# A change to a kernel

A Trainium2 kernel in raw Bass. Each change is traced through the code before it is run; then its result is given, and at the end why.

## The inputs

The reference program's inputs, by name, type and shape:

~~~text
x: float32 [8, 224, 512]
ctx_1024: float32 [8, 750, 512]
L0_attn_Wq: float32 [512, 512]
L0_attn_Wk: float32 [512, 512]
L0_attn_Wv: float32 [512, 512]
L0_attn_Wo: float32 [512, 512]
L0_attn_G1: float32 [512, 32]
L0_attn_G2: float32 [32, 512]
L0_attn_gamma: float32 [512]
L0_attn_beta: float32 [512]
L0_attn_theta: float32 [16, 1, 32]
L0_xattn_w_q: float32 [512, 512]
L0_xattn_w_kv: float32 [512, 1024]
L0_xattn_w_proj: float32 [512, 512]
L0_xattn_w_rel: float32 [1, 16]
L0_ffn_w_gate: float32 [2048, 512]
L0_ffn_w_up: float32 [2048, 512]
L0_ffn_w_down: float32 [512, 2048]
~~~

## The kernel

This version passes the check below. Parts that the changes do not touch are left out, as marked.

~~~python
import math
from contextlib import ExitStack
import concourse.bass as bass
from concourse import mybir
F32 = mybir.dt.float32
F32R = mybir.dt.float32r
BF16 = mybir.dt.bfloat16
I32 = mybir.dt.int32
ALU = mybir.AluOpType
ACT = mybir.ActivationFunctionType
AX = mybir.AxisListType
P = 128
D = 512
KT = D // P
HD = 32
HG = P // HD
NG = D // P
H = HG * NG
NT = 2
EPS = 1e-5
DMA = 16
MAGIC = 12582912.0
class BankUses:
    def __init__(self, start, order):
        self.start, self.order = start, order
    def after(self, name):
        return self.start + self.order.index(name) + 1
def wait_count(eng, sem, value):
    if not (isinstance(value, int) and value <= 0):
        eng.wait_ge(sem, value)
def wait_apart(eng, sem, value, passed):
    eng.wait_ge(sem, value)
    eng.sem_inc(passed, 1)
def products(nc, out, left, right, chunks, first=True, last=True):
    terms = [(i, j, c) for c in chunks for i, j in ((0, 0), (0, 1), (1, 0))]
    for n, (i, j, c) in enumerate(terms):
        ins = nc.tensor.matmul(out, left(i, c), right(j, c), start=first and n == 0,
                               stop=last and n == len(terms) - 1)
    return ins
def self_attention(nc, sems, x, Wq, Wk, Wv, Wo, G1, G2, gamma, beta, theta, x1, ffn_weights, w_abs):
    B, N, _ = x.shape
    T = N // NT
    FW = math.prod(ffn_weights[0].shape) // (B * P)
    TRI = N + T
    with ExitStack() as ctx:
        sb = lambda name, shape, dt=F32: ctx.enter_context(nc.sbuf_tensor("sa_" + name, shape, dt))
        ps = lambda name, shape: ctx.enter_context(nc.psum_tensor("sa_" + name, shape, F32))
        sem = lambda name: sems.enter_context(nc.semaphore("sa_" + name))
        ident = sb("ident", [P, P])
        ones = sb("ones", [P, P])
        mask = sb("mask", [T, TRI])
        rows = sb("rows", [P, 4 * NT, D])
        w_raw = rows[:].rearrange("p (a k) n -> p a k n", a=2)
        y, x_res, x_sum, o = (rows[0:T, NT * n:NT * (n + 1)] for n in range(4))
        w_hi = sb("w_hi", [P, 4, KT, D], F32R)
        w_lo = sb("w_lo", [P, 4, KT, D], F32R)
        g1_raw = sb("g1_raw", [P, KT, HD])
        g1 = sb("g1", [P, 2, KT, P], F32R)
        g2_raw = sb("g2_raw", [P, D])
        g2 = sb("g2", [P, D], F32R)
# ... lines 61 to 65 left out
        cs = sb("cs", [P, 2, NG, N])
        eps_half = sb("eps_half", [T, 2])
        x_raw = sb("x_raw", [T, NT, D])
        xn = sb("xn", [T, NT, D])
        x_st = sb("x_st", [T, NT, 6])
        x_mv = sb("x_mv", [T, NT, 2])
        x_ve = sb("x_ve", [T, NT])
        x_rs = sb("x_rs", [T, NT])
        xT_hi = sb("xT_hi", [P, KT, N], F32R)
        xT_lo = sb("xT_lo", [P, KT, N], F32R)
# ... lines 76 to 85 stand in the diff
        sg = sb("sg", [T, NT, D])
        y_st = sb("y_st", [T, NT, 6])
        y_mv = sb("y_mv", [T, NT, 2])
        y_ve = sb("y_ve", [T, NT])
# ... lines 90 to 99 stand in the diff
        w_split_hi, w_split_lo = sem("w_split_hi"), sem("w_split_lo")
        g_split = sem("g_split")
# ... lines 102 to 133 stand in the diff
            def load_x(b):
                if not (isinstance(b, int) and b == 0):
                    sp.wait_ge(xn_ready, NT * b)
                sp.dma_start(x_raw[:], x_rows[b]).then_inc(x_in, DMA)
            def load_residual(b):
                if not (isinstance(b, int) and b == 0):
# ... lines 140 to 142 left out
            def load_ffn_parts(b):
                if not (isinstance(b, int) and b == 0):
                    sp.wait_ge(fw_summed, 3 * b)
                for n, part in enumerate(fw_parts):
                    rows = part.shape[1] // P
                    sp.dma_start(fw[:, n].rearrange("p (a k) -> p a k", a=rows),
                                 part[b].rearrange("(p a) k -> p a k", a=rows)).then_inc(fw_in, DMA)
# ... lines 150 to 152 left out
            for n, w in enumerate((Wq, Wk, Wv, Wo)):
# ... lines 154 to 156 left out
                if n == 0:
                    sp.dma_start(g1_raw[:], G1.rearrange("(k p) n -> p k n", p=P)).then_inc(small_in, DMA)
                    for r in range(HG):
                        sp.dma_start(g2_raw[HD * r:HD * (r + 1), :], G2).then_inc(small_in, DMA)
# ... lines 161 to 163 left out
            with sp.Fori(0, B - 1) as b:
                load_x(b + 1)
                load_residual(b)
                load_ffn_parts(b)
            load_residual(B - 1)
            load_ffn_parts(B - 1)
        @block.gpsimd
        def _(pool):
# ... lines 172 to 181 stand in the diff
                nc.gpsimd.affine_select(out=mask[:, c:c + T], in_=mask[:, c:c + T], compare_op=ALU.is_ge, fill=0.0,
                                        base=0, pattern=[[1, T]], channel_multiplier=-1).then_inc(const_made, 1)
            def rstd(b, mv, ve, rs, ready, veps, done, eps=EPS):
                wait_apart(pool, ready, NT * (b + 1), pool_passed)
                nc.gpsimd.tensor_scalar(ve[:], mv[:, :, 1], eps, None, ALU.add).then_inc(veps, 1)
                pool.wait_ge(veps, b + 1)
                nc.gpsimd.tensor_tensor(rs[:], ve[:], eps_half[:], ALU.pow).then_inc(done, 1)
            def finish(b):
                pool.wait_ge(res_in, DMA * (b + 1))
                pool.wait_ge(o_ready, NT * b)
                for t in range(NT):
                    add = nc.gpsimd.tensor_tensor(x_sum[:, t], x_res[:, t], beta_b[:], ALU.add)
                add.then_inc(beta_added, 1)
                rstd(b, y_mv, y_ve, y_rs, y_meanvar, y_veps, y_rstd, 4 * EPS)
                pool.wait_ge(o_ready, NT * (b + 1))
                pool.dma_start(x1_rows[b], o).then_inc(stored, DMA)
            def add_sums(b):
                pool.wait_ge(fw_summed, 3 * (b + 1))
                wait_count(pool, fw_added, b)
# ... lines 201 to 260 stand in the diff
            act.wait_ge(table_step, 8)
# ... lines 262 to 284 stand in the diff
            def statistics(b):
                dve.wait_ge(x_in, DMA * (b + 1))
                for t in range(NT):
                    V.bn_stats(x_st[:, t], x_raw[:, t]).then_inc(x_stats, 1)
            def mean_and_variance(b):
                wait_apart(dve, x_stats, NT * (b + 1), dve_passed)
                for t in range(NT):
                    V.bn_aggr(x_mv[:, t], x_st[:, t]).then_inc(x_meanvar, 1)
            def normalise(b):
                dve.wait_ge(x_meanvar, NT * (b + 1))
                dve.wait_ge(x_rstd, b + 1)
# ... lines 296 to 335 stand in the diff
                    V.bn_stats(y_st[:, t], y[:, t]).then_inc(y_stats, 1)
            def centre_output(b):
                wait_apart(dve, y_stats, NT * (b + 1), dve_passed)
                for t in range(NT):
                    V.bn_aggr(y_mv[:, t], y_st[:, t]).then_inc(y_meanvar, 1)
                for t in range(NT):
                    dve.wait_ge(y_meanvar, NT * b + t + 1)
                    V.scalar_tensor_tensor(out=y[:, t], in0=y[:, t], scalar=y_mv[:, t, 0:1], in1=gamma_b[:],
                                           op0=ALU.subtract, op1=ALU.mult).then_inc(y_scaled, 1)
            def finish_output(b):
                dve.wait_ge(y_rstd, b + 1)
                dve.wait_ge(beta_added, b + 1)
                wait_count(dve, stored, DMA * b)
                for t in range(NT):
                    dve.wait_ge(y_scaled, NT * b + t + 1)
                    V.scalar_tensor_tensor(out=o[:, t], in0=y[:, t], scalar=y_rs[:, t:t + 1], in1=x_sum[:, t],
                                           op0=ALU.mult, op1=ALU.add).then_inc(o_ready, 1)
            def split_t(b):
# ... lines 354 to 363 stand in the diff
                for g in range(NG):
                    for c in range(2):
                        last = V.tensor_scalar(angle[:, c, g], pos[:], theta_c[:, g:g + 1], None, ALU.mult)
                last.then_inc(table_step, 1)
                dve.wait_ge(table_step, 2)
# ... lines 369 to 371 left out
                for c in range(2):
                    last = V.tensor_scalar(turns[:, c], angle[:, c], 1 / two_pi, 0.25 if c == 0 else 0.0, ALU.mult, ALU.add)
                last.then_inc(table_step, 1)
                dve.wait_ge(table_step, 3)
                V.tensor_scalar(turns[:], turns[:], MAGIC, -MAGIC, ALU.add, ALU.add).then_inc(table_step, 1)
                angle2, turns2 = (a[:].rearrange("p c g n -> p (c g n)") for a in (angle, turns))
                for n, part in enumerate((high, middle, two_pi - high - middle)):
                    dve.wait_ge(table_step, 4 + n)
                    V.scalar_tensor_tensor(out=angle2, in0=turns2, scalar=-part, in1=angle2, op0=ALU.mult,
                                           op1=ALU.add).then_inc(table_step, 1)
                dve.wait_ge(table_step, 7)
                LIMIT = 3.1415925
                V.tensor_scalar(angle[:, 0], angle[:, 0], math.pi / 2, LIMIT, ALU.add, ALU.min)
                V.tensor_scalar(angle[:, 1], angle[:, 1], -LIMIT, LIMIT, ALU.max, ALU.min).then_inc(table_step, 1)
            def split_weight(n):
                dve.wait_ge(w_split_hi, n + 1)
                V.tensor_tensor(w_lo[:, n], w_raw[:, n % 2], w_hi[:, n].bitcast(F32), ALU.subtract).then_inc(w_split_lo, 1)
            def split_gate_weights():
                dve.wait_ge(small_in, 7 * DMA)
                for k in range(KT):
                    wide = g1_raw[:, k].unsqueeze(1).broadcast_to([P, HG, HD])
                    V.tensor_copy(g1[:, 0, k].rearrange("p (r e) -> p r e", r=HG), wide)
                V.tensor_copy(g2[:], g2_raw[:]).then_inc(g_split, 1)
                dve.wait_ge(g_split, 1)
                for k in range(KT):
                    wide = g1_raw[:, k].unsqueeze(1).broadcast_to([P, HG, HD])
                    V.tensor_tensor(g1[:, 1, k].rearrange("p (r e) -> p r e", r=HG), wide,
                                    g1[:, 0, k].rearrange("p (r e) -> p r e", r=HG).bitcast(F32), ALU.subtract)
                for r in (2, 3):
# ... lines 401 to 573 stand in the diff
    T = N // NT
    KB = 125
    NK = S // KB
    SEG = S // 2 + 1
    OVER = 2 * SEG - S
    NB = NK // 2
    PARTS = 3 * HD
# ... lines 581 to 583 left out
    SCALE = HD ** -0.5
    DEN = 256
    LAST = NG - 1
    fill = {
        (0, 0): ["A:K2"], (0, 1): ["B:K2"], (0, 3): ["A:X", "B:X"],
        (1, 0): ["A:K3"], (1, 1): ["B:K3"], (1, 2): ["A:q0", "B:r0"], (1, 3): ["A:r1", "B:r2"], (1, 4): ["A:r3", "B:r4"],
        (2, 0): ["A:r5", "B:q1"], (2, 1): ["A:K0"], (2, 2): ["B:K0"], (2, 3): ["A:q2"],
        (3, 0): ["A:K1"], (3, 1): ["B:K1"], (3, 2): ["B:q3"],
# ... lines 592 to 610 left out
    def before_loop():
        return {r: BankUses(0, o[0]) for r, o in order3.items()}
    def in_loop(b):
        return {r: BankUses(len(o[0]) + len(o[1]) * b, o[1]) for r, o in order3.items()}
    def after_loop():
        return {r: BankUses(len(o[0]) + len(o[1]) * (B - 1), o[2]) for r, o in order3.items()}
    with ExitStack() as ctx:
        sb = lambda name, shape, dt=F32: ctx.enter_context(nc.sbuf_tensor("xa_" + name, shape, dt))
        ps = lambda name, shape: ctx.enter_context(nc.psum_tensor("xa_" + name, shape, F32))
        sem = lambda name: sems.enter_context(nc.semaphore("xa_" + name))
        ident = sb("ident", [P, P])
        ones = sb("ones", [P, P])
        eps_half = sb("eps_half", [T, 2])
        w_hi = sb("w_hi", [P, 4, KT, D], F32R)
        w_lo = sb("w_lo", [P, 4, KT, D], F32R)
# ... lines 626 to 636 left out
        xn = sb("xn", [T, NT, D])
        x_st = sb("x_st", [T, NT, 6])
        x_mv = sb("x_mv", [T, NT, 2])
        x_ve = sb("x_ve", [T, NT])
        x_rs = sb("x_rs", [T, NT])
        xT_hi = sb("xT_hi", [P, KT, N], F32R)
        xT_lo = sb("xT_lo", [P, KT, N], F32R)
# ... lines 644 to 646 left out
        oT_hi = sb("oT_hi", [P, NG, N], F32R)
        oT_lo = sb("oT_lo", [P, NG, N], F32R)
# ... lines 649 to 656 left out
        psO = ps("psO", [P, 512])
        psR = ps("psR", [P, 2, 512])
        bank = {"A": psR[:, 0], "B": psR[:, 1]}
        w_in = [sem("w_in0"), sem("w_in1")]
        w_split_hi, w_split_lo = sem("w_split_hi"), sem("w_split_lo")
        const_made, wr_in, bias_step, rows_in = sem("const_made"), sem("wr_in"), sem("bias_step"), sem("rows_in")
        c_in, x_in, res_in, stored = sem("c_in"), sem("x_in"), sem("res_in"), sem("stored")
        x_stats, x_meanvar, x_veps, x_rstd, xn_ready = (sem(n) for n in ("x_stats", "x_meanvar", "x_veps", "x_rstd", "xn_ready"))
        dve_passed, pool_passed, sp_passed = sem("dve_passed"), sem("pool_passed"), sem("sp_passed")
        full = {r: sem("full_" + r) for r in "AB"}
        high = {r: sem("high_" + r) for r in "AB"}
        read = {r: sem("read_" + r) for r in "AB"}
# ... lines 669 to 674 left out
        den_ready, o_ready, oT_hi_ready, oT_ready = (sem(n) for n in ("den_ready", "o_ready", "oT_hi_ready", "oT_ready"))
# ... lines 676 to 684 left out
        def _(sp):
# ... lines 686 to 689 left out
            def pack_keys(b, g, u):
                n = NG * b + g
                for r in "AB":
                    wait_apart(sp, read[r], u[r].after(f"K{g}"), sp_passed)
# ... lines 694 to 699 left out
            def pack_queries(b, pair, u):
# ... lines 701 to 704 left out
                gs = slice(2 * pair, 2 * pair + 2)
# ... lines 706 to 746 left out
        def _(pool):
# ... lines 748 to 762 left out
            def rstd(b):
                wait_apart(pool, x_meanvar, NT * (b + 1), pool_passed)
                nc.gpsimd.tensor_scalar(x_ve[:], x_mv[:, :, 1], EPS, None, ALU.add).then_inc(x_veps, 1)
                pool.wait_ge(x_veps, b + 1)
                nc.gpsimd.tensor_tensor(x_rs[:], x_ve[:], eps_half[:], ALU.pow).then_inc(x_rstd, 1)
# ... lines 768 to 860 left out
        def _(dve):
# ... lines 862 to 865 left out
            def normalise(b):
# ... lines 867 to 877 left out
            def take(name, b, u, nb):
# ... lines 879 to 883 left out
                if what[0] == "K":
                    cols = slice(seg * SEG, (seg + 1) * SEG)
                    src, hi, lo = bank[r][:, 0:SEG], k_st[:, 0, cols], k_st[:, 1, cols]
                elif what[0] == "r":
                    cols = slice(int(number) * KB, (int(number) + 1) * KB)
                    src, hi, lo = bank[r][:, 0:KT * KB].rearrange("p (k n) -> p k n", k=KT), cT_hi[:, :, cols], cT_lo[:, :, cols]
                elif what[0] == "X":
                    ks = slice(2 * seg, 2 * seg + 2)
# ... lines 892 to 908 left out
            def divide(b, s):
# ... lines 910 to 914 left out
                half = P // 2
                V.tensor_tensor(o_f[0:half], psO[0:half, 0:N], den[half:P], ALU.mult)
                V.tensor_tensor(o_f[half:P], psO[half:P, 0:N], den[0:half], ALU.mult).then_inc(o_ready, 1)
            def slot(s, b, u, last):
                n = NG * b + s
                for j in range(HG):
                    items = maxima_at[j] if maxima_in(s, last) else ()
# ... lines 922 to 1140 left out
def ternary_ffn(nc, sems, x2, w_gate, w_up, w_down, w_abs, out):
    rows = x2.shape[0] * x2.shape[1]
    TILES = rows // P
    I = w_gate.shape[0]
    CW = 512
    NC = I // CW
# ... lines 1147 to 1151 left out
    WP = WN // PARTS
    QMAX = 127.0
    TINY = 1e-5
    with ExitStack() as ctx:
        sb = lambda name, shape, dt=F32: ctx.enter_context(nc.sbuf_tensor("ff_" + name, shape, dt))
        ps = lambda name, shape, dt=F32: ctx.enter_context(nc.psum_tensor("ff_" + name, shape, dt))
        sem = lambda name: sems.enter_context(nc.semaphore("ff_" + name))
        ones = sb("ones", [P, P])
        ident = sb("ident", [P, P], BF16)
# ... lines 1161 to 1171 left out
        x_mv = sb("x_mv", [P, 2])
        x_ve = sb("x_ve", [P, 1])
        x_rs = sb("x_rs", [P, 1])
        xn = sb("xn", [P, D])
# ... lines 1176 to 1183 left out
        gate = sb("gate", [P, 2, CW])
# ... lines 1185 to 1200 left out
        const_made = sem("const_made")
# ... lines 1202 to 1206 left out
        x_stats, x_meanvar, x_veps, x_rstd, xn_ready = (sem(n) for n in ("x_stats", "x_meanvar", "x_veps", "x_rstd", "xn_ready"))
# ... lines 1208 to 1260 left out
            def rstd(i):
                wait_apart(pool, x_meanvar, i + 1, pool_passed)
                nc.gpsimd.tensor_scalar(x_ve[:], x_mv[:, 1:2], EPS, None, ALU.add).then_inc(x_veps, 1)
                pool.wait_ge(x_veps, i + 1)
                nc.gpsimd.tensor_tensor(x_rs[:], x_ve[:], eps_half[:], ALU.pow).then_inc(x_rstd, 1)
# ... lines 1266 to 1291 left out
            def silu(i, c):
                act.wait_ge(gu_full, NC * i + c + 1)
                if c == 0:
                    act.wait_ge(deq_ready, i + 1)
                if not (is_first(i) and c < 2):
                    act.wait_ge(h_ready, NC * i + c - 1)
                nc.scalar.activation(gate[:, c % 2], psG[:, c % 2], ACT.Silu, scale=deq[:, 0:1]).then_inc(gate_ready, 1)
# ... lines 1299 to 1346 left out
            def statistics(i):
                dve.wait_ge(x_in, DMA * (i + 1))
                V.bn_stats(x_st[:], x_raw[:]).then_inc(x_stats, 1)
                wait_apart(dve, x_stats, i + 1, dve_passed)
                V.bn_aggr(x_mv[:], x_st[:]).then_inc(x_meanvar, 1)
            def normalise(i):
                dve.wait_ge(x_meanvar, i + 1)
                dve.wait_ge(x_rstd, i + 1)
                V.tensor_scalar(xn[:], x_raw[:], x_mv[:, 0:1], x_rs[:], ALU.subtract, ALU.mult).then_inc(xn_ready, 1)
                dve.wait_ge(xn_ready, i + 1)
                V.tensor_reduce(x_big[:], xn[:], AX.X, ALU.max, apply_absolute_value=True).then_inc(x_big_ready, 1)
# ... lines 1358 to 1481 left out
            def turn_x(i):
                pe.wait_ge(xq_ready, i + 1)
                wait_count(pe, xq_T_ready, i)
                for k in range(KT):
                    last = M.transpose(psX[:, k * P:(k + 1) * P], xq[:, k * P:(k + 1) * P], ident[:])
                last.then_inc(xq_turned, 1)
# ... lines 1488 to 1538 left out
def decoder_layer(nc, x, context, Wq, Wk, Wv, Wo, G1, G2, gamma, beta, theta, w_q, w_kv, w_proj, w_rel,
                  w_gate, w_up, w_down, out):
    x1 = nc.dram_tensor("x1_dram", x.shape, F32, kind="Internal").ap()
    x2 = nc.dram_tensor("x2_dram", x.shape, F32, kind="Internal").ap()
# ... lines 1543 to 1568 left out
~~~

## The check

Each version is built for the chip and then run in the instruction-level simulator with its race detector on. The run must end, and the outputs must be finite and agree with the reference within bounds. A version can fail by a data race, a semaphore race, a deadlock, NaN or inf, wrong values, a read of memory that it has not written, or a refusal by the build. The simulator fills memory that was never written with NaN and refuses most reads of bytes that still belong to an earlier tile.

## Change 1, to the kernel above

~~~diff
--- before.py
+++ after.py
@@ -76,10 +76,10 @@
         sq = sb("sq", [P, 2, 2, N])
         angle = sb("angle", [P, 2, NG, N])
         turns = sb("turns", [P, 2, NG, N])
-        q_own = sb("q_own", [P, NG, 2, HG, N])
+        q_rot = sb("q_rot", [P, NG, 2, N])
         k_rot = sb("k_rot", [P, NG, 2, N])
         v = sb("v", [T, NT, D])
-        et = sb("et", [T, 4, TRI])
+        et = sb("et", [T, 2, HG, TRI])
         oT_hi = sb("oT_hi", [P, NG, N], F32R)
         oT_lo = sb("oT_lo", [P, NG, N], F32R)
         t4 = sb("t4", [P, N], F32R)
@@ -90,10 +90,10 @@
         y_rs = sb("y_rs", [T, NT])
         fw = sb("fw", [P, 3, FW])
         fw_sum = sb("fw_sum", [P, 3])
-        psA = ps("psA", [P, 2, 512])
-        psP = ps("psP", [P, 2, 512])
-        psE = ps("psE", [P, 2, 512])
-        psO = ps("psO", [P, 2, 512])
+        psR = ps("psR", [P, 3, 512])
+        psE = ps("psE", [P, HG, 512])
+        psO = ps("psO", [P, 512])
+        bank = {r: psR[:, n] for n, r in enumerate("ABC")}
         w_in = [sem("w_in0"), sem("w_in1")]
         small_in, theta_in = sem("small_in"), sem("theta_in")
         const_made = sem("const_made")
@@ -102,32 +102,40 @@
         table_step, table_sin = sem("table_step"), sem("table_sin")
         x_in, res_in = sem("x_in"), sem("res_in")
         x_stats, x_meanvar, x_veps, x_rstd, xn_ready = (sem(n) for n in ("x_stats", "x_meanvar", "x_veps", "x_rstd", "xn_ready"))
-        xT_hi_ready, xT_lo_ready = sem("xT_hi_ready"), sem("xT_lo_ready")
+        xT_hi_ready = sem("xT_hi_ready")
         sq_ready, rot_ready = sem("sq_ready"), sem("rot_ready")
         v_ready = sem("v_ready")
-        e_full, masked, et_free = sem("e_full"), sem("masked"), sem("et_free")
+        e_full, masked, attended = sem("e_full"), sem("masked"), sem("attended")
         oT_hi_ready, oT_lo_ready = sem("oT_hi_ready"), sem("oT_lo_ready")
-        t4_hi_ready, t4_lo_ready = sem("t4_hi_ready"), sem("t4_lo_ready")
-        sg_ready, y_gated, y_stats, y_meanvar, y_veps, y_rstd, y_scaled = (
-            sem(n) for n in ("sg_ready", "y_gated", "y_stats", "y_meanvar", "y_veps", "y_rstd", "y_scaled"))
+        t4_hi_ready = sem("t4_hi_ready")
+        y_gated, y_stats, y_meanvar, y_veps, y_rstd, y_scaled = (
+            sem(n) for n in ("y_gated", "y_stats", "y_meanvar", "y_veps", "y_rstd", "y_scaled"))
         beta_added, o_ready, stored = sem("beta_added"), sem("o_ready"), sem("stored")
         dve_passed, pool_passed = sem("dve_passed"), sem("pool_passed")
         fw_in, fw_summed, fw_added = sem("fw_in"), sem("fw_summed"), sem("fw_added")
-        full = {r: sem("full_" + r) for r in ("A", "P0", "P1")}
-        order = {
-            "A": (["X", "V"], ["X", "V", "Y"], ["Y"]),
-            "P0": (["QK0", "QK2", "T"], ["QK0", "QK2", "G0", "T"], ["G0"]),
-            "P1": (["QK1", "QK3"], ["QK1", "QK3", "G1"], ["G1"]),
-        }
-        def before_loop():
-            return {r: BankUses(0, o3[0]) for r, o3 in order.items()}
-        def in_loop(b):
-            return {r: BankUses(len(o3[0]) + len(o3[1]) * b, o3[1]) for r, o3 in order.items()}
-        def after_loop():
-            return {r: BankUses(len(o3[0]) + len(o3[1]) * (B - 1), o3[2]) for r, o3 in order.items()}
+        full = {r: sem("full_" + r) for r in "ABC"}
+        read = {r: sem("read_" + r) for r in "ABC"}
+        place = {"Y0": "A", "Y1": "B", "X0": "C", "X1": "A", "G0": "B", "G1": "C",
+                 "QK0": "A", "QK1": "B", "QK2": "C", "V0": "A", "QK3": "B", "V1": "C", "T": "A"}
+        phases = (["X0", "X1", "QK0", "QK1", "QK2", "V0", "QK3", "V1", "T"],
+                  ["X0", "X1", "G0", "G1", "QK0", "QK1", "QK2", "V0", "QK3", "V1", "T"],
+                  ["Y0", "Y1", "X0", "X1", "G0", "G1", "QK0", "QK1", "QK2", "V0", "QK3", "V1", "T"],
+                  ["Y0", "Y1", "G0", "G1"],
+                  ["Y0", "Y1"])
+        order = {r: [[n for n in names if place[n] == r] for names in phases] for r in "ABC"}
+        def uses(phase, b=1):
+            def start(o):
+                before = sum(len(names) for names in o[:min(phase, 2)])
+                return before if phase < 2 else before + len(o[2]) * (b - 1) if phase == 2 else (
+                    before + len(o[2]) * (B - 2) + (len(o[3]) if phase == 4 else 0))
+            return {r: BankUses(start(o), o[phase]) for r, o in order.items()}
+        def filled(eng, name, u):
+            eng.wait_ge(full[place[name]], u[place[name]].after(name))
+        def taken(eng, name, u):
+            eng.wait_ge(read[place[name]], u[place[name]].after(name))
         x_rows = x.rearrange("b (t p) d -> b p t d", t=NT)
         x1_rows = x1.rearrange("b (t p) d -> b p t d", t=NT)
-        CONSTS = 9
+        CONSTS = 8
         block = ctx.enter_context(nc.Block())
         @block.sync
         def _(sp):
@@ -172,10 +180,9 @@
             nc.gpsimd.memset(ones[:], 1.0).then_inc(const_made, 1)
             nc.gpsimd.memset(mask[:], 1.0).then_inc(const_made, 1)
             nc.gpsimd.memset(eps_half[:], -0.5).then_inc(const_made, 1)
-            nc.gpsimd.memset(q_own[:], 0.0).then_inc(const_made, 1)
             nc.gpsimd.memset(w_abs, 0.0).then_inc(const_made, 1)
             nc.gpsimd.iota(pos_i[:], [[1, N]], base=0, channel_multiplier=0).then_inc(const_made, 1)
-            pool.wait_ge(const_made, 6)
+            pool.wait_ge(const_made, 5)
             nc.gpsimd.affine_select(out=ident[:], in_=ones[:], compare_op=ALU.is_equal, fill=0.0, base=0,
                                     pattern=[[1, P]], channel_multiplier=-1).then_inc(const_made, 1)
             for c in (0, N):
@@ -201,60 +208,83 @@
                 nc.gpsimd.tensor_tensor(w_abs, w_abs, fw_sum[:], ALU.add).then_inc(fw_added, 1)
             rstd(0, x_mv, x_ve, x_rs, x_meanvar, x_veps, x_rstd)
             pool.wait_ge(small_in, 7 * DMA)
-            with pool.Fori(0, B - 1) as b:
+            rstd(1, x_mv, x_ve, x_rs, x_meanvar, x_veps, x_rstd)
+            add_sums(0)
+            with pool.Fori(1, B - 1) as b:
                 rstd(b + 1, x_mv, x_ve, x_rs, x_meanvar, x_veps, x_rstd)
-                finish(b)
+                finish(b - 1)
                 add_sums(b)
+            finish(B - 2)
+            add_sums(B - 1)
             finish(B - 1)
-            add_sums(B - 1)
             pool.wait_ge(stored, B * DMA)
         @block.scalar
         def _(act):
             def split_weight(n):
                 act.wait_ge(w_in[n % 2], DMA * (n // 2 + 1))
                 nc.scalar.activation(w_hi[:, n], w_raw[:, n % 2], ACT.Copy).then_inc(w_split_hi, 1)
-            def turn_x(b, u):
-                act.wait_ge(full["A"], u["A"].after("X"))
+            def turn_x(half, b, u):
+                filled(act, f"X{half}", u)
                 if not (isinstance(b, int) and b == 0):
-                    act.wait_ge(full["P0"], u["P0"].after("QK0") - 1)
-                nc.scalar.activation(xT_hi[:].rearrange("p (a k) n -> p a (k n)", a=2), psA[:, :, 0:2 * N],
+                    act.wait_ge(full["A"], u["A"].after("X1") - 1)
+                    act.wait_ge(full["C"], u["C"].after("X0") - 1)
+                ks = slice(2 * half, 2 * half + 2)
+                nc.scalar.activation(xT_hi[:, ks], bank[place[f"X{half}"]][:, 0:2 * N].rearrange("p (k n) -> p k n", k=2),
                                      ACT.Copy).then_inc(xT_hi_ready, 1)
             def silu(g, b, u):
                 n = NG * b + g
-                r = f"P{g % 2}"
-                act.wait_ge(full[r], u[r].after(f"QK{g}"))
+                r = place[f"QK{g}"]
+                filled(act, f"QK{g}", u)
                 if not (isinstance(b, int) and b == 0 and g < 2):
                     act.wait_ge(rot_ready, n - 1)
-                nc.scalar.activation(sq[:, g % 2], psP[:, g % 2, 0:2 * N].rearrange("p (a n) -> p a n", a=2),
-                                     ACT.Silu).then_inc(sq_ready, 1)
-            def copy_v(b, u):
-                act.wait_ge(full["A"], u["A"].after("V"))
-                act.wait_ge(et_free, 4 + H * b)
-                nc.scalar.activation(v[:], psA[0:T, :, :], ACT.Copy).then_inc(v_ready, 1)
+                nc.scalar.activation(sq[:, g % 2], bank[r][:, 0:2 * N].rearrange("p (a n) -> p a n", a=2),
+                                     ACT.Silu).then_inc(read[r], 1)
+            def copy_v(t, b, u):
+                r = place[f"V{t}"]
+                filled(act, f"V{t}", u)
+                wait_count(act, attended, NG * b)
+                nc.scalar.activation(v[:, t], bank[r][0:T, :], ACT.Copy).then_inc(read[r], 1)
             def copy_t(b, u):
-                act.wait_ge(full["P0"], u["P0"].after("T"))
-                if not (isinstance(b, int) and b == 0):
-                    act.wait_ge(full["P1"], u["P1"].after("G1"))
-                nc.scalar.activation(t4[:], psP[:, 0, 0:N], ACT.Copy).then_inc(t4_hi_ready, 1)
-            def split_o(b):
-                act.wait_ge(et_free, 4 + H * (b + 1))
-                nc.scalar.activation(oT_hi[:].rearrange("p (a g) n -> p a (g n)", a=2), psO[:, :, 0:2 * N],
+                filled(act, "T", u)
+                nc.scalar.activation(t4[:], bank["A"][:, 0:N], ACT.Copy).then_inc(t4_hi_ready, 1)
+            def split_o(half, b):
+                act.wait_ge(attended, NG * b + 2 * half + 2)
+                gs = slice(2 * half, 2 * half + 2)
+                nc.scalar.activation(oT_hi[:, gs], psO[:, 0:2 * N].rearrange("p (g n) -> p g n", g=2),
                                      ACT.Copy).then_inc(oT_hi_ready, 1)
             def gate(b, u):
                 for t in range(NT):
-                    r = f"P{t}"
-                    act.wait_ge(full[r], u[r].after(f"G{t}"))
-                    act.wait_ge(y_gated, NT * b)
-                    nc.scalar.activation(sg[:, t], psP[0:T, t, :], ACT.Tanh, scale=0.5).then_inc(sg_ready, 1)
+                    r = place[f"G{t}"]
+                    filled(act, f"G{t}", u)
+                    wait_count(act, y_gated, NT * b)
+                    nc.scalar.activation(sg[:, t], bank[r][0:T, :], ACT.Tanh, scale=0.5).then_inc(read[r], 1)
             def sum_ffn_parts(b):
                 act.wait_ge(fw_in, 3 * DMA * (b + 1))
                 wait_count(act, fw_added, b)
                 for n in range(3):
                     nc.scalar.activation(fw[:, n], fw[:, n], ACT.Abs, accum_out=fw_sum[:, n:n + 1]).then_inc(fw_summed, 1)
-            u = before_loop()
+            def project_next(b, u):
+                for g in range(3):
+                    silu(g, b + 1, u)
+                copy_v(0, b + 1, u)
+                silu(3, b + 1, u)
+                copy_v(1, b + 1, u)
+                copy_t(b + 1, u)
+            def iteration(b, u, last=False):
+                split_o(0, b)
+                if not last:
+                    turn_x(0, b + 1, u)
+                    turn_x(1, b + 1, u)
+                gate(b, u)
+                split_o(1, b)
+                if not last:
+                    project_next(b, u)
+                sum_ffn_parts(b)
+            u = uses(0)
             split_weight(0)
             split_weight(1)
-            turn_x(0, u)
+            turn_x(0, 0, u)
+            turn_x(1, 0, u)
             split_weight(2)
             silu(0, 0, u)
             silu(1, 0, u)
@@ -262,23 +292,14 @@
             nc.scalar.activation(cs[:], angle[:], ACT.Sin).then_inc(table_sin, 1)
             split_weight(3)
             silu(2, 0, u)
+            copy_v(0, 0, u)
             silu(3, 0, u)
-            copy_v(0, u)
+            copy_v(1, 0, u)
             copy_t(0, u)
-            with act.Fori(0, B - 1) as b:
-                u = in_loop(b)
-                turn_x(b + 1, u)
-                for g in range(NG):
-                    silu(g, b + 1, u)
-                split_o(b)
-                copy_v(b + 1, u)
-                gate(b, u)
-                copy_t(b + 1, u)
-                sum_ffn_parts(b)
-            u = after_loop()
-            sum_ffn_parts(B - 1)
-            split_o(B - 1)
-            gate(B - 1, u)
+            iteration(0, uses(1))
+            with act.Fori(1, B - 1) as b:
+                iteration(b, uses(2, b))
+            iteration(B - 1, uses(3), True)
         @block.vector
         def _(dve):
             V = nc.vector
@@ -296,40 +317,36 @@
                 for t in range(NT):
                     V.tensor_scalar(xn[:, t], x_raw[:, t], x_mv[:, t, 0:1], x_rs[:, t:t + 1], ALU.subtract,
                                     ALU.mult).then_inc(xn_ready, 1)
-            def turn_x(b, u):
-                dve.wait_ge(xT_hi_ready, b + 1)
-                V.tensor_tensor(xT_lo[:].rearrange("p (a k) n -> p a (k n)", a=2), psA[:, :, 0:2 * N],
-                                xT_hi[:].rearrange("p (a k) n -> p a (k n)", a=2).bitcast(F32),
-                                ALU.subtract).then_inc(xT_lo_ready, 1)
-            def rotate(g, b):
-                dve.wait_ge(sq_ready, NG * b + g + 1)
+            def turn_x(half, b):
+                dve.wait_ge(xT_hi_ready, 2 * b + half + 1)
+                r = place[f"X{half}"]
+                ks = slice(2 * half, 2 * half + 2)
+                V.tensor_tensor(xT_lo[:, ks], bank[r][:, 0:2 * N].rearrange("p (k n) -> p k n", k=2),
+                                xT_hi[:, ks].bitcast(F32), ALU.subtract).then_inc(read[r], 1)
+            def rotate(g, b, u):
+                taken(dve, f"QK{g}", u)
                 if not (isinstance(b, int) and b == 0):
-                    dve.wait_ge(e_full, H * b - H + HG * (g + 1))
-                V.tensor_tensor(k_rot[:, g], sq[:, g % 2, 1].unsqueeze(1).broadcast_to([P, 2, N]), cs[:, :, g], ALU.mult)
-                for j in range(HG):
-                    own = slice(HD * j, HD * (j + 1))
-                    last = V.tensor_tensor(q_own[own, g, :, j], sq[own, g % 2, 0].unsqueeze(1).broadcast_to([HD, 2, N]),
-                                           cs[own, :, g], ALU.mult)
-                last.then_inc(rot_ready, 1)
-            def mask_energies(g, b, between=()):
-                for j in range(HG):
-                    h = HG * g + j
-                    dve.wait_ge(e_full, H * b + h + 1)
-                    dve.wait_ge(et_free, H * b + h + 1)
-                    V.tensor_tensor(et[:, j], psE[0:T, j % 2, 0:TRI], mask[:], ALU.mult).then_inc(masked, 1)
-                    if j < len(between):
-                        between[j]()
-            def split_o(b):
-                dve.wait_ge(oT_hi_ready, b + 1)
-                V.tensor_tensor(oT_lo[:].rearrange("p (a g) n -> p a (g n)", a=2), psO[:, :, 0:2 * N],
-                                oT_hi[:].rearrange("p (a g) n -> p a (g n)", a=2).bitcast(F32),
-                                ALU.subtract).then_inc(oT_lo_ready, 1)
-            def gate_output(b, u):
-                dve.wait_ge(full["A"], u["A"].after("Y"))
-                for t in range(NT):
-                    dve.wait_ge(sg_ready, NT * b + t + 1)
-                    V.scalar_tensor_tensor(out=y[:, t], in0=sg[:, t], scalar=1.0, in1=psA[0:T, t, :], op0=ALU.add,
-                                           op1=ALU.mult).then_inc(y_gated, 1)
+                    dve.wait_ge(e_full, NG * b - NG + g + 1)
+                V.tensor_tensor(q_rot[:, g], sq[:, g % 2, 0].unsqueeze(1).broadcast_to([P, 2, N]), cs[:, :, g], ALU.mult)
+                V.tensor_tensor(k_rot[:, g], sq[:, g % 2, 1].unsqueeze(1).broadcast_to([P, 2, N]), cs[:, :, g],
+                                ALU.mult).then_inc(rot_ready, 1)
+            def mask_energies(g, b):
+                dve.wait_ge(e_full, NG * b + g + 1)
+                if not (isinstance(b, int) and b == 0 and g < 2):
+                    dve.wait_ge(attended, NG * b + g - 1)
+                V.tensor_tensor(et[:, g % 2], psE[0:T, :, 0:TRI], mask[:].unsqueeze(1).broadcast_to([T, HG, TRI]),
+                                ALU.mult).then_inc(masked, 1)
+            def split_o(half, b):
+                dve.wait_ge(oT_hi_ready, 2 * b + half + 1)
+                gs = slice(2 * half, 2 * half + 2)
+                V.tensor_tensor(oT_lo[:, gs], psO[:, 0:2 * N].rearrange("p (g n) -> p g n", g=2),
+                                oT_hi[:, gs].bitcast(F32), ALU.subtract).then_inc(oT_lo_ready, 1)
+            def gate_output(t, b, u, gated):
+                r = place[f"Y{t}"]
+                filled(dve, f"Y{t}", u)
+                taken(dve, f"G{t}", gated)
+                V.scalar_tensor_tensor(out=y[:, t], in0=sg[:, t], scalar=1.0, in1=bank[r][0:T, :], op0=ALU.add,
+                                       op1=ALU.mult).then_inc(y_gated, 1)
             def output_statistics(b):
                 for t in range(NT):
                     dve.wait_ge(y_gated, NT * b + t + 1)
@@ -354,10 +371,10 @@
                 dve.wait_ge(t4_hi_ready, b + 1)
                 for r in (1, 3):
                     rows = slice(HD * r, HD * (r + 1))
-                    last = V.tensor_tensor(t4[rows, :], psP[rows, 0, 0:N], t4[rows, :].bitcast(F32), ALU.subtract)
-                last.then_inc(t4_lo_ready, 1)
+                    last = V.tensor_tensor(t4[rows, :], bank["A"][rows, 0:N], t4[rows, :].bitcast(F32), ALU.subtract)
+                last.then_inc(read["A"], 1)
             def make_tables():
-                dve.wait_ge(const_made, 6)
+                dve.wait_ge(const_made, 5)
                 dve.wait_ge(theta_in, DMA)
                 V.tensor_copy(pos[:], pos_i[:]).then_inc(table_step, 1)
                 dve.wait_ge(table_step, 1)
@@ -401,173 +418,182 @@
                     rows = slice(HD * r, HD * (r + 1))
                     last = V.tensor_tensor(g2[rows, :], g2_raw[rows, :], g2[rows, :].bitcast(F32), ALU.subtract)
                 last.then_inc(g_split, 1)
-            dve.sem_inc(masked, 2)
-            dve.sem_inc(et_free, 4)
-            u = before_loop()
+            def iteration(b, u, gated=None, last=False):
+                mask_energies(0, b)
+                if not last:
+                    statistics(b + 1)
+                    mean_and_variance(b + 1)
+                if gated is not None:
+                    gate_output(0, b - 1, u, gated)
+                mask_energies(1, b)
+                if not last:
+                    normalise(b + 1)
+                if gated is not None:
+                    gate_output(1, b - 1, u, gated)
+                mask_energies(2, b)
+                split_o(0, b)
+                if not last:
+                    turn_x(0, b + 1)
+                    turn_x(1, b + 1)
+                mask_energies(3, b)
+                if gated is not None:
+                    output_statistics(b - 1)
+                    centre_output(b - 1)
+                if not last:
+                    rotate(0, b + 1, u)
+                split_o(1, b)
+                if gated is not None:
+                    finish_output(b - 1)
+                if not last:
+                    for g in range(1, NG):
+                        rotate(g, b + 1, u)
+                    split_t(b + 1)
+            u = uses(0)
             statistics(0)
             mean_and_variance(0)
             normalise(0)
             split_weight(0)
             split_weight(1)
-            turn_x(0, u)
+            turn_x(0, 0)
+            turn_x(1, 0)
             split_weight(2)
             make_tables()
             split_gate_weights()
             dve.wait_ge(table_sin, 1)
             dve.wait_ge(const_made, CONSTS)
-            rotate(0, 0)
+            rotate(0, 0, u)
             split_weight(3)
-            rotate(1, 0)
-            rotate(2, 0)
-            rotate(3, 0)
+            rotate(1, 0, u)
+            rotate(2, 0, u)
+            rotate(3, 0, u)
             split_t(0)
-            mask_energies(0, 0)
-            with dve.Fori(0, B - 1) as b:
-                u = in_loop(b)
-                mask_energies(1, b, [lambda: statistics(b + 1), lambda: mean_and_variance(b + 1), lambda: normalise(b + 1)])
-                mask_energies(2, b, [lambda: turn_x(b + 1, u)])
-                mask_energies(3, b, [lambda: None, lambda: rotate(0, b + 1)])
-                rotate(1, b + 1)
-                split_o(b)
-                rotate(2, b + 1)
-                rotate(3, b + 1)
-                gate_output(b, u)
-                split_t(b + 1)
-                mask_energies(0, b + 1, [lambda: output_statistics(b), lambda: centre_output(b), lambda: finish_output(b)])
-            u = after_loop()
-            for g in range(1, NG):
-                mask_energies(g, B - 1)
-            split_o(B - 1)
-            gate_output(B - 1, u)
+            iteration(0, uses(1))
+            iteration(1, uses(2, 1), uses(1))
+            with dve.Fori(2, B - 1) as b:
+                iteration(b, uses(2, b), uses(2, b - 1))
+            iteration(B - 1, uses(3), uses(2, B - 2), True)
+            for t in range(NT):
+                gate_output(t, B - 1, uses(4), uses(3))
             output_statistics(B - 1)
             centre_output(B - 1)
             finish_output(B - 1)
         @block.tensor
         def _(pe):
             M = nc.tensor
-            def transpose_x(b, u):
+            def free(name, u):
+                wait_count(pe, read[place[name]], u[place[name]].after(name) - 1)
+                return bank[place[name]]
+            def done(last, name):
+                last.then_inc(full[place[name]], 1)
+            def transpose_x(half, b, u):
                 pe.wait_ge(xn_ready, NT * (b + 1))
-                use("X", b)
-                for k in range(KT):
+                out = free(f"X{half}", u)
+                for k in (0, 1):
                     for t in range(NT):
-                        c = (k % 2) * N + t * T
-                        last = M.transpose(psA[:, k // 2, c:c + T], xn[:, t, k * P:(k + 1) * P], ident[0:T, 0:T])
-                last.then_inc(full["A"], 1)
-            def use(name, b):
-                first = isinstance(b, int) and b == 0
-                if name == "X" and not first:
-                    pe.wait_ge(y_gated, NT * (b - 1))
-                elif name == "V":
-                    pe.wait_ge(xT_lo_ready, b + 1)
-                elif name == "QK0" and not first:
-                    pe.wait_ge(t4_lo_ready, b)
-                elif name == "QK1" and not first:
-                    pe.wait_ge(sg_ready, NT * (b - 1))
-                elif name in ("QK2", "QK3"):
-                    pe.wait_ge(sq_ready, NG * b + int(name[2]) - 1)
+                        c = k * N + t * T
+                        last = M.transpose(out[:, c:c + T], xn[:, t, (2 * half + k) * P:(2 * half + k + 1) * P], ident[0:T, 0:T])
+                done(last, f"X{half}")
             def project_qk(g, b, u):
+                out = free(f"QK{g}", u)
                 if g == 0:
-                    pe.wait_ge(xT_lo_ready, b + 1)
-                use(f"QK{g}", b)
+                    taken(pe, "X0", u)
+                    taken(pe, "X1", u)
                 for w in range(2):
-                    last = products(nc, psP[:, g % 2, w * N:(w + 1) * N],
+                    last = products(nc, out[:, w * N:(w + 1) * N],
                                     lambda i, k: (w_hi, w_lo)[i][:, w, k, g * P:(g + 1) * P],
                                     lambda i, k: (xT_hi, xT_lo)[i][:, k, :], range(KT))
-                last.then_inc(full[f"P{g % 2}"], 1)
-            def project_v(b, u):
-                use("V", b)
-                for t in range(NT):
-                    last = products(nc, psA[0:T, t, :], lambda i, k: (xT_hi, xT_lo)[i][:, k, t * T:(t + 1) * T],
-                                    lambda i, k: (w_hi, w_lo)[i][:, 2, k, :], range(KT))
-                last.then_inc(full["A"], 1)
+                done(last, f"QK{g}")
+            def project_v(t, b, u):
+                out = free(f"V{t}", u)
+                done(products(nc, out[0:T, :], lambda i, k: (xT_hi, xT_lo)[i][:, k, t * T:(t + 1) * T],
+                              lambda i, k: (w_hi, w_lo)[i][:, 2, k, :], range(KT)), f"V{t}")
             def project_t(b, u):
-                if not (isinstance(b, int) and b == 0):
-                    pe.wait_ge(sg_ready, NT * b)
-                else:
-                    pe.wait_ge(sq_ready, NG)
-                products(nc, psP[:, 0, 0:N], lambda i, k: g1[:, i, k, :],
-                         lambda i, k: (xT_hi, xT_lo)[i][:, k, :], range(KT)).then_inc(full["P0"], 1)
-            def energies(g, j, b):
-                h = HG * g + j
-                if j == 0:
-                    pe.wait_ge(rot_ready, NG * b + g + 1)
-                pe.wait_ge(masked, H * b + h + 1)
+                out = free("T", u)
+                done(products(nc, out[:, 0:N], lambda i, k: g1[:, i, k, :],
+                              lambda i, k: (xT_hi, xT_lo)[i][:, k, :], range(KT)), "T")
+            def energies(g, b):
+                pe.wait_ge(rot_ready, NG * b + g + 1)
+                wait_count(pe, masked, NG * b + g)
                 for t in range(NT):
                     cols = slice(0, N) if t == 0 else slice(N, TRI)
                     for c in range(2):
-                        last = M.matmul(psE[0:T, j % 2, cols], k_rot[:, g, c, t * T:(t + 1) * T],
-                                        q_own[:, g, c, j, t * T:N], start=c == 0, stop=c == 1)
+                        for j in range(HG):
+                            own = slice(HD * j, HD * (j + 1))
+                            last = M.matmul(psE[0:T, j, cols], k_rot[own, g, c, t * T:(t + 1) * T],
+                                            q_rot[own, g, c, t * T:N], start=c == 0, stop=c == 1)
                 last.then_inc(e_full, 1)
-            def attend(g, pair, b):
-                js = (2 * pair, 2 * pair + 1)
-                h = HG * g + js[1]
-                pe.wait_ge(masked, 2 + H * b + h + 1)
-                if g == 0 and pair == 0:
-                    pe.wait_ge(v_ready, b + 1)
-                    wait_count(pe, oT_lo_ready, b)
+            def attend(g, b, v_uses):
+                pe.wait_ge(masked, NG * b + g + 1)
+                if g == 0:
+                    taken(pe, "V0", v_uses)
+                    taken(pe, "V1", v_uses)
+                if g % 2 == 0:
+                    wait_count(pe, oT_lo_ready, 2 * b + g // 2)
                 cols = (g % 2) * N
                 for t in range(NT):
-                    for j in js:
+                    es = slice(0, N) if t == 0 else slice(N, TRI)
+                    for j in range(HG):
                         h = HG * g + j
-                        es = slice(0, N) if t == 0 else slice(N, TRI)
-                        last = M.matmul(psO[HD * j:HD * (j + 1), g // 2, cols + t * T:cols + N], v[:, t, h * HD:(h + 1) * HD],
-                                        et[:, j, es], start=t == 0, stop=t == NT - 1)
-                        if t == NT - 1:
-                            last.then_inc(et_free, 1)
-            def heads(g, b, between=None):
-                for j in range(HG):
-                    energies(g, j, b)
-                    if j == 1 and g > 0:
-                        attend(g - 1, 1, b)
-                    if j == 2:
-                        attend(g, 0, b)
-                if between is not None:
-                    between()
-                if g == NG - 1:
-                    attend(g, 1, b)
-            def gates(b, u):
-                if not (isinstance(b, int) and b == B - 1):
-                    pe.wait_ge(sq_ready, NG * (b + 2))
-                pe.wait_ge(t4_lo_ready, b + 1)
+                        last = M.matmul(psO[HD * j:HD * (j + 1), cols + t * T:cols + N], v[:, t, h * HD:(h + 1) * HD],
+                                        et[:, g % 2, j, es], start=t == 0, stop=t == NT - 1)
+                last.then_inc(attended, 1)
+            def gates(b, u, t_uses):
+                taken(pe, "T", t_uses)
                 for t in range(NT):
-                    M.matmul(psP[0:T, t, :], t4[:, t * T:(t + 1) * T], g2[:], start=True,
-                             stop=True).then_inc(full[f"P{t}"], 1)
-            def project_o(b, u):
-                pe.wait_ge(oT_lo_ready, b + 1)
-                if not (isinstance(b, int) and b == B - 1):
-                    pe.wait_ge(v_ready, b + 2)
-                for t in range(NT):
-                    last = products(nc, psA[0:T, t, :], lambda i, k: (oT_hi, oT_lo)[i][:, k, t * T:(t + 1) * T],
-                                    lambda i, k: (w_hi, w_lo)[i][:, 3, k, :], range(KT))
-                last.then_inc(full["A"], 1)
+                    out = free(f"G{t}", u)
+                    done(M.matmul(out[0:T, :], t4[:, t * T:(t + 1) * T], g2[:], start=True, stop=True), f"G{t}")
+            def project_o(t, b, u):
+                out = free(f"Y{t}", u)
+                pe.wait_ge(oT_lo_ready, 2 * (b + 1))
+                done(products(nc, out[0:T, :], lambda i, k: (oT_hi, oT_lo)[i][:, k, t * T:(t + 1) * T],
+                              lambda i, k: (w_hi, w_lo)[i][:, 3, k, :], range(KT)), f"Y{t}")
+            def iteration(b, u, earlier, first=False, last=False):
+                energies(0, b)
+                if not first:
+                    project_o(0, b - 1, u)
+                energies(1, b)
+                attend(0, b, earlier)
+                if not first:
+                    project_o(1, b - 1, u)
+                energies(2, b)
+                attend(1, b, earlier)
+                if not last:
+                    transpose_x(0, b + 1, u)
+                    transpose_x(1, b + 1, u)
+                gates(b, u, earlier)
+                energies(3, b)
+                attend(2, b, earlier)
+                if not last:
+                    project_qk(0, b + 1, u)
+                attend(3, b, earlier)
+                if not last:
+                    project_qk(1, b + 1, u)
+                    project_qk(2, b + 1, u)
+                    project_v(0, b + 1, u)
+                    project_qk(3, b + 1, u)
+                    project_v(1, b + 1, u)
+                    project_t(b + 1, u)
             pe.wait_ge(const_made, CONSTS)
-            u = before_loop()
-            transpose_x(0, u)
+            u = uses(0)
+            transpose_x(0, 0, u)
+            transpose_x(1, 0, u)
             pe.wait_ge(w_split_lo, 2)
-            for g in range(NG):
+            for g in range(3):
                 project_qk(g, 0, u)
             pe.wait_ge(w_split_lo, 3)
-            project_v(0, u)
+            project_v(0, 0, u)
+            project_qk(3, 0, u)
+            project_v(1, 0, u)
             pe.wait_ge(g_split, 2)
             project_t(0, u)
+            iteration(0, uses(1), uses(0), first=True)
             pe.wait_ge(w_split_lo, 4)
-            with pe.Fori(0, B - 1) as b:
-                u = in_loop(b)
-                heads(0, b)
-                heads(1, b, lambda: transpose_x(b + 1, u))
-                heads(2, b, lambda: project_qk(0, b + 1, u))
-                heads(3, b, lambda: project_qk(1, b + 1, u))
-                project_qk(2, b + 1, u)
-                project_qk(3, b + 1, u)
-                project_v(b + 1, u)
-                gates(b, u)
-                project_o(b, u)
-                project_t(b + 1, u)
-            u = after_loop()
-            for g in range(NG):
-                heads(g, B - 1)
-            gates(B - 1, u)
-            project_o(B - 1, u)
+            iteration(1, uses(2, 1), uses(1))
+            with pe.Fori(2, B - 1) as b:
+                iteration(b, uses(2, b), uses(2, b - 1))
+            iteration(B - 1, uses(3), uses(2, B - 2), last=True)
+            for t in range(NT):
+                project_o(t, B - 1, uses(4))
 def cross_attention(nc, sems, x1, ctx_rows, w_q, w_kv, w_proj, w_rel, x2):
     B, N, _ = x1.shape
     S = ctx_rows.shape[1]
~~~

### Trace

Step 1. Hunks in order.
- Buffers: `q_own` becomes `q_rot [P, NG, 2, N]`; `et` becomes `[T, 2, HG, TRI]`.
- PSUM: `psR` 3 banks, `psE` 4, `psO` 1; `bank` names A, B, C.
- Semaphores: `xT_lo_ready`, `t4_lo_ready`, `sg_ready` and `et_free` go; `attended` and `read[r]` come; `place`, `phases`, `uses`, `filled`, `taken`; `CONSTS` 8.
- Pool: one memset fewer, wait 5 for 6; `rstd(1)` and `add_sums(0)` peeled; `finish` one trip later.
- Scalar: `turn_x` and `split_o` by halves, `copy_v` per t; `silu`, `copy_v` and `gate` increment `read[r]`; new `iteration`.
- Vector: `turn_x`, `rotate`, `mask_energies`, `split_o`, `gate_output` and `split_t` rewritten; new `iteration`.
- Tensor: `free`/`done`; `energies` in four row tiles; `attend` per g; `project_o` postponed to the next iteration.

Step 2. Space. PSUM is 3 + 4 + 1 = 8 banks, the whole memory. `q_own` held 32·N fp32 and `q_rot` holds 8·N; `et` grows by 4·TRI = 6·N. SBUF shrinks by 18·N elements, so space refuses nothing.

Step 3. Constants. The memsets of `ones`, `mask`, `eps_half` and `w_abs` plus the iota give 5, then one select for `ident` and two for `mask`: 8. This agrees with `pool.wait_ge(const_made, 5)` and `CONSTS = 8`. `q_rot` needs no zero fill, since `rotate` writes all 128 partitions.

Step 4. Are the row-tiled energies legal? `k_rot[own, ...]` and `q_rot[own, ...]` both start at 32j, and each j writes its own bank `psE[0:T, j, cols]`. The Trainium skill's TensorE page allows such tiles, and its PSUM page warns only against different row tiles in one bank. For each t and j, c=0 starts and c=1 adds; `start` clears only bits, so the finished t=0 columns stay. The increment sits on the last matmul; the TensorE page says matmuls complete in program order, so it covers all four j. `mask_energies` reads after `e_full >= 4b+g+1`, and the next `energies` waits for `masked >= 4b+g`. Closed.

Step 5. `et` and `psO`. Writing `et[:, g % 2]` waits for `attended >= 4b+g-1`, which is the end of attend(g-2); for b=1, g=0 that is 3, attend(2,0), the right slot. In `psO`, attend(2,0) reuses the columns of attend(0,0) after `oT_lo_ready >= 1`; attend(0,1) waits for 2. Scalar reads after 2 or 4 attends. Each j is a quadrant of its own, so its start clears no other open group. No conflict here.

Step 6. Rotation buffers. `rotate(g, b)` waits for `e_full >= 4b-4+g+1`, the energies of the same g one trip earlier, and `silu` n waits for `rot_ready >= n-1` before it reuses `sq`. Both hold at n=4 (3 rotations done).

Step 7. Use counts per bank. From `place` and `phases`:
A: phase 0 X1, QK0, V0, T (4); phase 1 the same (4); phase 2 Y0, X1, QK0, V0, T (5).
B: QK1, QK3 (2); G0, QK1, QK3 (3); Y1, G0, QK1, QK3 (4).
C: X0, QK2, V1 (3); X0, G1, QK2, V1 (4); then 4.
Who makes each `read` increment? X0 and X1: Vector `turn_x`. QK: `silu`. V: `copy_v`. G: `gate`. T: `split_t`, `last.then_inc(read["A"], 1)`. Y0 and Y1 are read by `gate_output`, which ends `op1=ALU.mult).then_inc(y_gated, 1)`. That leaves a question: does anything increment `read` for Y?

Step 8. Before following it, iteration 0. The prologue leaves read[A]=4, read[B]=2, read[C]=3. Tensor with uses(1): X0 frees at C>=3; X1 at A>=4; gates take T at A>=4; G0 frees at B>=2; G1 needs C>=4, met by Vector's `turn_x(0, 1)` after `split_o(0, 0)`, which needs only attended 2. Then QK0 frees at A>=5, given by `turn_x(1, 1)`. Scalar does gate, then split_o(1), which needs attended 4; tensor issues project_qk(0) and attend(3), neither of which needs a silu of batch 1. Vector's rotate(0,1) waits for silu(0,1), reached after scalar's split_o(1). All move. At the end of iteration 0 read[A]=8, read[B]=5, read[C]=7.

Step 9. Iteration 1 with `uses(2, 1)`: starts are A 8, B 5, C 7. `project_o(0, 0)`: free Y0 waits for read[A] >= 8, met; full[A] becomes 9. `project_o(1, 0)`: free Y1 waits for read[B] >= 5, met. Vector's `gate_output(0, 0, u, gated)` waits for full[A] >= 9 and for G0's read, then increments y_gated alone. Its second call does likewise. read[A] stays 8 and read[B] stays 5.

Step 10. Tensor goes on: energies 2, attend 1, `transpose_x(0, 2, u)` with C>=7, met. Then `transpose_x(1, 2, u)`: `u["A"].after("X1")` = 8 + 1 + 1 = 10, so `free` waits for read[A] >= 9. The possible further increments on A are X1's `turn_x(1, 2)`, which waits for scalar's xT_hi of the X1 fill that tensor has not made, and QK0, V0 and T, all later in tensor's order. None can come.

Step 11. Might a hidden line supply it? `read` in this function is a name introduced by the change, and the left-out unchanged lines belong to the earlier version, which had no such dictionary here. `output_statistics` waits for `y_gated` and increments `y_stats`; it does not touch `read`. The question of step 7 has answer no. `gates(1, ...)` would stall likewise: G0 needs read[B] >= 5 + 1, with Y1 never counted.

Step 12. Who else stops? Scalar's `turn_x(1, 2)` waits for full[A] >= 10 and never moves; vector stalls in `turn_x(1, 2)` on xT_hi_ready; pool and sync follow. The stall needs no particular schedule. `iteration(1, uses(2, 1), uses(1))` is traced outside the loop, so it is always reached.

Step 13. Could a race come before it? `xT_hi` is overwritten for batch 1 only after full[A] >= 4 and full[C] >= 3, with T as the last A use, so every reader of xT is done. `t4` is rewritten after the next T fill, which follows the gates on tensor. `oT_hi` for batch 1 is rewritten after attended 6, behind both `project_o`. `copy_v` waits for the attends of the earlier batch. `xn` is rewritten by Vector behind `e_full` of energies issued after the transposes. `read[A]` has two incrementing engines, but their turns are ordered by `free` and `full`. Nothing earlier is seen.

Step 14. Weighing. The missing `read` increments for Y0 and Y1 leave tensor one count short at `transpose_x(1, 2)` on every schedule. A semaphore race on the shared `read` counters is a remote alternative. The forecast is a hang in iteration 1.

Verdict before the run: it deadlocks (chance of passing: 3 in 100).

### Result

The version deadlocked.

~~~text
DeadlockException: Deadlock detected!
simulate(): machine quiescent with 14 timeline(s) still parked — deadlock:
  Core 0: DVE waits for ACT, ACT waits for PE, PE waits for DVE.
  The program has branches, so an instruction said to be still to come may never run.
  Core 0: DVE is stuck at I-546 (TensorTensor, kernel.py:324): sa_xT_hi_ready (Sem117) is 5 and must be >= 6. ACT I-301 (Activation, kernel.py:232) adds 1 on each pass of its loop, and ACT is stuck in that loop at I-306; 1 more instruction would add to it.
  Core 0: ACT is stuck at I-306 (EventSemaphore, just before kernel.py:232): sa_full_A (Sem141) is 9 and must be >= 10. PE I-1350 (Matmult, kernel.py:494) would add 1, but comes 3 instructions after I-1347, where PE is stuck; 10 more instructions would add to it.
  Core 0: PE is stuck at I-1347 (Matmult, kernel.py:494): sa_read_A (Sem144) is 8 and must be >= 9. DVE I-546 (TensorTensor, kernel.py:324) would add 1, but DVE is stuck at it; 5 more instructions would add
~~~

## Trying a fix

Step 10 found this: `transpose_x(1, 2, u)` needs `sa_read_A` at 9 and it stays 8, so `sa_full_A` stays 9 and `sa_xT_hi_ready` 5. The last line is cut. `gate_output` must count Y0 and Y1 in `read`; its old `y_gated` waits can use those counts.

~~~diff
--- before.py
+++ after.py
@@ -257,5 +257,6 @@
                     r = place[f"G{t}"]
                     filled(act, f"G{t}", u)
-                    wait_count(act, y_gated, NT * b)
+                    if f"Y{t}" in u[place[f"Y{t}"]].order:
+                        taken(act, f"Y{t}", u)
                     nc.scalar.activation(sg[:, t], bank[r][0:T, :], ACT.Tanh, scale=0.5).then_inc(read[r], 1)
             def sum_ffn_parts(b):
@@ -347,8 +348,8 @@
                 taken(dve, f"G{t}", gated)
                 V.scalar_tensor_tensor(out=y[:, t], in0=sg[:, t], scalar=1.0, in1=bank[r][0:T, :], op0=ALU.add,
-                                       op1=ALU.mult).then_inc(y_gated, 1)
-            def output_statistics(b):
+                                       op1=ALU.mult).then_inc(read[r], 1)
+            def output_statistics(b, u):
                 for t in range(NT):
-                    dve.wait_ge(y_gated, NT * b + t + 1)
+                    taken(dve, f"Y{t}", u)
                     V.bn_stats(y_st[:, t], y[:, t]).then_inc(y_stats, 1)
             def centre_output(b):
@@ -438,5 +439,5 @@
                 mask_energies(3, b)
                 if gated is not None:
-                    output_statistics(b - 1)
+                    output_statistics(b - 1, u)
                     centre_output(b - 1)
                 if not last:
@@ -475,5 +476,5 @@
             for t in range(NT):
                 gate_output(t, B - 1, uses(4), uses(3))
-            output_statistics(B - 1)
+            output_statistics(B - 1, uses(4))
             centre_output(B - 1)
             finish_output(B - 1)
~~~

Each bank use now has one `read` increment, so A gains 5 per full iteration and B and C 4, as `uses` counts. `gate` and `output_statistics` wait for the read of their own Y tile; later increments follow the tensor engine's wait for it. Phases 3 and 4 also add up. The risk is a race or a wrong value in the later iterations that the hang hid, though the traced order shows none. Chance of passing: 84 in 100.

The patched version failed with a data race.

~~~text
RaceCondition: Single-core race (core 0)
WRITE(sa_rows) without proper synchronization with prior op READ(sa_rows) which is DVE instruction #293, but this WRITE is only synchronized with DVE instructions through #292.
Prior Instruction I-783 : DVE TensorScalarPtr wait:S[sa_y_scaled]>=13 out=[dt.float32@sa_rows_set+3072:[[4096, 112], [1, 512]]] in=[dt.float32@sa_rows_set:[[4096, 112], [1, 512]], dt.float32@sa_y_rs_set:[[2, 112], [1, 1]], dt.float32@sa_rows_set+2048:[[4096, 112], [1, 512]]] op0=AluOpType.mult reverse0=False op1=AluOpType.add reverse1=False apply_transpose=False is_tensor_scalar_addr=False is_scalar_tensor_tensor=True is_tensor_tensor_scan=False negate_second_output=False  update:S[sa_o_ready]++1
[cut]
~~~

### A second try, on top of the first

The hang is gone, so the first cause held; a fault it hid now shows. The prior read is `finish_output`: `sa_y_scaled>=13` is `NT * b + t + 1` with b = 6, t = 0, reading `y[:, 0]` at offset 0 of `sa_rows` and raising `sa_o_ready`. The write is cut from the message; by the code it is likely `gate_output(0, B - 1, ...)` after `iteration(B - 1, ..., True)`. There `finish_output(B - 2)` follows `split_o(1, B - 1)`, and with `last=True` nothing follows it in the iteration. `full` of Y0 leads back through `oT_lo_ready` only to `split_o`, likely instruction #292, one before the read. The change moved `gate_output` there without a wait on the old readers of `y`. It must wait for `o_ready` at `NT * b`, wherever it is called.

~~~diff
--- before.py
+++ after.py
@@ -347,4 +347,5 @@
                 filled(dve, f"Y{t}", u)
                 taken(dve, f"G{t}", gated)
+                wait_count(dve, o_ready, NT * b)
                 V.scalar_tensor_tensor(out=y[:, t], in0=sg[:, t], scalar=1.0, in1=bank[r][0:T, :], op0=ALU.add,
                                        op1=ALU.mult).then_inc(read[r], 1)
~~~

`o_ready` reaches `NT * b` when `finish_output(b - 1)` has completed for both tiles, and every `gate_output(t, b, ...)` stands after that call in Vector's order. The wait therefore orders the read before the write and cannot hang; batch 0 skips it. Later `o_ready` increments follow the wait. In the tail `y_st`, `y_mv`, `o` and `sg` already have waits of their own. Wrong values, or a race in the few instructions not reached, remain possible. Chance of passing: 88 in 100.

The patched version passed the check.

The completed run confirms both repairs together under the check; the patched version was not run on a chip. It cures both faults and gives up no part of the change. The first try's "the traced order shows none" was false: the next run found a race at `sa_rows`. The message printed does not name the writer, but the wait that cured the race was added in `gate_output` alone. The second try said that the change moved `gate_output` there; in the tail it is `finish_output(B - 2)` that the change moved behind the last `split_o`. The second try also said that the wait is a must wherever `gate_output` is called, which is more than the code asks. Outside the tail, `split_t(b + 1)` follows `finish_output(b - 1)` on Vector and makes the `read["A"]` increment that the next Y0 fill waits for, so the old readers of `y` are covered there already. `y_gated` stays declared but unused.

## Why change 1 failed

A reuse that waits for a count of all earlier reads needs one increment per listed use, made by the last reader of that use or ordered after it. This follows from the code's own counts. The kernel before the change did not count reads here: `pe.wait_ge(y_gated, NT * (b - 1))` ordered X after Y. A chip would hang too (not run), since the Trainium skill's page on debugging hangs gives unsatisfiable semaphore waits as a cause.

The second rule, as the check applies it, is that a compute instruction may overwrite a buffer only where waits or an explicit drain, direct or through other engines, cover its last reader, even on the same engine; the race detector reported such a read. No run on a chip shows whether Vector's own order would have kept that read before the write. Before the change, `finish_output(b)` ran between parts of `mask_energies(0, b + 1, ...)`. The later `masked` increments on Vector led through the tensor engine to the next Y fill, so `full["A"]` also covered the old reads of `y`. In the last iteration the change left no `rotate` or `split_t` after `finish_output(B - 2)`, so that call stands after the last Vector increment that the final Y fills wait for.

The trace in hindsight. The forecast of a hang was right, and by the true cause. Steps 7 to 10 decided it, by asking who increments `read` for Y0 and Y1 and then counting bank A up to `transpose_x(1, 2, u)`. Steps 10 and 12 named the three waiting engines as reported.

Step 11 leaned on left-out lines, arguing that they predate `read`; the first repair removed the hang, which bears it out. Its further stall at G0 lies behind the stop and was not run. The patched version counts Y1, so that stall is gone there. Step 13 looked for races before the hang and did not look at reuse of `y`. The first repair uncovered one at `sa_rows`, and the patched version passed once `gate_output` also waited for `o_ready`.

To carry over. When a change replaces separate waits with one counter per bank, list every name in the order table and find the instruction that increments the counter for each. If the last reader of a use still increments only its old semaphore, and nothing else counts that use, the next reuse of the bank is left one count short. When a stage is moved, also check at the loop's tail that a wait covers the last readers of each buffer it overwrites.
